# A change to a kernel

A Trainium2 kernel in raw Bass. Each change is traced through the code before it is run; then its result is given, and at the end why.

## The inputs

From the reference program:

~~~python
kernel_name = 'mk_gps_d2_gnn_r8_3b41a7'
~~~

The reference program's inputs, by name, type and shape:

~~~text
x: float32 [1250, 512]
src: int32 [20000]
dst: int32 [20000]
L0_gnn_W_self: float32 [512, 512]
L0_gnn_W_neigh: float32 [512, 512]
L0_gnn_bias: float32 [512]
L0_gnn_gamma: float32 [512]
L0_gnn_beta: float32 [512]
L0_mix_W_v: float32 [512, 512]
L0_mix_W_theta: float32 [512, 512]
L0_ffn_Wq: float32 [512, 1024]
L0_ffn_bq: float32 [1024]
L0_ffn_keys: float32 [8, 2, 256, 64]
L0_ffn_w_down: float32 [65536, 512]
L0_ffn_w_up: float32 [65536, 512]
L1_gnn_W_qkv: float32 [1536, 512]
L1_gnn_b_qkv: float32 [1536]
L1_gnn_W_ff: float32 [512, 512]
L1_gnn_b_ff: float32 [512]
L1_mix_w_qkv: float32 [1536, 512]
L1_mix_w_out: float32 [512, 512]
L1_mix_b_out: float32 [512]
L1_ffn_gw1: float32 [512, 256]
L1_ffn_gb1: float32 [256]
L1_ffn_gw2: float32 [256, 8]
L1_ffn_gb2: float32 [8]
L1_ffn_we1: float32 [8, 512, 1024]
L1_ffn_be1: float32 [8, 1024]
L1_ffn_we2: float32 [8, 1024, 512]
L1_ffn_be2: float32 [8, 512]
~~~

## The kernel

This version passes the check below. Parts that the changes do not touch are left out, as marked.

~~~python
from contextlib import ExitStack
import concourse.bass as bass
from concourse import mybir
F32 = mybir.dt.float32
F32R = mybir.dt.float32r
BF16 = mybir.dt.bfloat16
F16 = mybir.dt.float16
I32 = mybir.dt.int32
U32 = mybir.dt.uint32
U16 = mybir.dt.uint16
ALU = mybir.AluOpType
ACT = mybir.ActivationFunctionType
AX = mybir.AxisListType.X
P = 128
N = 1250
NT = -(-N // P)
NP = NT * P
TAIL = N - (NT - 1) * P
D = 512
KC = D // P
# ... lines 21 to 24 left out
HEADS = 8
NKEYS = 256
TOPK = 8
EXP = 8
HID = 1024
HC = HID // P
SPLIT = 4
# ... lines 32 to 34 left out
class Core:
    def __init__(self, nc, ctx, ins, out):
        self.nc, self.ctx, self.ins, self.out = nc, ctx, ins, out
        self.x = ctx.enter_context(nc.sbuf_tensor("x_rows", [P, NT, D], F32))
        self.xnT = ctx.enter_context(nc.sbuf_tensor("xnT", [P, KC, NP], F32))
        self.ident = ctx.enter_context(nc.sbuf_tensor("ident", [P, P], F32))
        self.shares = nc.dram_tensor("edge_shares", (NT, P, NT, P), F32, kind="Internal").ap()
# ... lines 42 to 47 stand in the diff
        self.live = []
        self.stage, self.passed = 0, None
    def sem(self, name):
        self.live.append(self.nc.alloc_semaphore(name=name))
        return self.live[-1]
    def end_stage(self):
        self.nc.clear_and_free_semaphores(self.live)
        self.live, self.passed = [], None
        self.nc.all_engine_barrier()
class RowStats:
    def __init__(self, c, st, tag):
        sb = lambda n, s: st.enter_context(c.nc.sbuf_tensor(tag + n, s, F32))
        self.c, self.stats, self.mv, self.rstd = c, sb("stats", [P, NT, 6]), sb("mv", [P, NT, 2]), sb("rstd", [P, NT])
        self.root = sb("root", [P, NT])
        self.s_mv, self.s_root = c.sem(tag + "moments"), c.sem(tag + "root")
    def moments(self, dve, part):
        lo, hi = ((0, SPLIT), (SPLIT, NT))[part]
        for t in range(lo, hi):
            dve.bn_stats(self.stats[:, t, :], self.c.x[:, t, :])
        dve.drain()
        for t in range(lo, hi):
            dve.bn_aggr(self.mv[:, t, :], self.stats[:, t, :])
        dve.drain()
        dve.tensor_scalar(self.rstd[:, lo:hi], self.mv[:, lo:hi, 1], EPS, None, ALU.add).then_inc(self.s_mv, 1)
        dve.wait_ge(self.s_root, part + 1)
        dve.reciprocal(self.rstd[:, lo:hi], self.root[:, lo:hi])
        dve.drain()
    def roots(self, act):
        for part, (lo, hi) in enumerate(((0, SPLIT), (SPLIT, NT))):
            act.wait_ge(self.s_mv, part + 1)
            act.activation(self.root[:, lo:hi], self.rstd[:, lo:hi], ACT.Sqrt).then_inc(self.s_root, 1)
    def normalise(self, dve, t, dst):
        one = bass.ds(t, 1)
        return dve.tensor_scalar(dst, self.c.x[:, one, :], self.mv[:, one, 0], self.rstd[:, one], ALU.subtract, ALU.mult)
# ... lines 82 to 89 left out
def stage_prepare(c, keep, ahead):
    nc, ins = c.nc, c.ins
    neigh, kv = keep
    ws, keys, bias, gamma = ahead
    with ExitStack() as st:
        sb = lambda n, s, d=F32: st.enter_context(nc.sbuf_tensor(n, s, d))
# ... lines 96 to 105 left out
        row = sb("row", [1, 6, NT * NG], F16)
# ... lines 107 to 109 left out
        node_i, node_id = sb("node_i", [P, NP], I32), sb("node_id", [P, NP], F16)
        zero = sb("zero", [P, D], BF16)
        hot_dst, hot_src = sb("hot_dst", [EC, 2, 4, P], BF16), sb("hot_src", [EC, 2, 4, NP], BF16)
        cnt16, mask, share, shareT = sb("cnt16", [P, 2, NP], U16), sb("mask", [P, 2, NP], BF16), sb("share", [P, NP]), sb("shareT", [P, NT, P])
        deg, rdeg, unlinked = sb("deg", [P, 2]), sb("rdeg", [P, 2]), sb("unlinked", [P, 1])
        psB, psT = ps("psB", [P, 6, D]), ps("psT", [P, 2, D])
        names = ("tail", "x0", "x", "edges_in", "w", "ahead", "id0", "id", "ones", "zero", "const", "edge_f", "ends", "edge_tr",
                 "edges", "bounds", "rows", "tr", "tdone", "gram", "gout", "flip", "flipped", "bar", "sum", "mm", "ev", "mean", "near", "nout",
# ... lines 118 to 124 left out
        def _(sp):
            sp.dma_start(edge_i[:, 0, :], ins["src"].rearrange("(g e) -> g e", g=NG)).then_inc(s["edges_in"], 16)
            sp.dma_start(edge_i[:, 1, :], ins["dst"].rearrange("(g e) -> g e", g=NG)).then_inc(s["edges_in"], 16)
            for name, lo, hi in (("x0", 0, SPLIT), ("x", SPLIT, NT - 1)):
                sp.dma_start(c.x[:, lo:hi, :], ins["x"][lo * P:hi * P, :].rearrange("(t p) d -> p t d", p=P)).then_inc(s[name], 16)
            sp.wait_ge(s["tail"], 1)
            sp.dma_start(c.x[0:TAIL, NT - 1, :], ins["x"][(NT - 1) * P:N, :]).then_inc(s["x"], 16)
            for w, name in ((wv, "W_vT"), (wth, "W_thetaT"), (wn, "W_neighT")):
                sp.dma_start(w[:, :, :], ins[name].rearrange("(k p) n -> p k n", p=P)).then_inc(s["w"], 16)
            sp.dma_start(beta[:, :], ins["beta"].partition_broadcast(P)).then_inc(s["w"], 16)
            sp.dma_start(ws[:, :, :], ins["W_selfT"].rearrange("(k p) n -> p k n", p=P)).then_inc(s["ahead"], 16)
            for dst, name in ((bias, "bias"), (gamma, "gamma")):
# ... lines 137 to 142 stand in the diff
                    sp.wait_ge(s["cnt_out"], j * 2 + (b + 1))
                    sp.dma_start(c.counts[bass.ds(t, 1), :, :].rearrange("a p n -> p (a n)"), cnt16[:, b, :]).then_inc(s[f"stored{b}"], 16)
                    sp.wait_ge(s["masked"], j * 2 + (b + 1))
                    sp.dma_start(c.masks[bass.ds(t, 1), :, :].rearrange("a p n -> p (a n)"), mask[:, b, :]).then_inc(s[f"stored{b}"], 16)
                    wait_alone(c, sp, s["turned_out"], j * 6 + (3 * b + 3))
                    sp.dma_start(c.shares[bass.ds(t, 1), :, :, :].rearrange("u p a n -> p (u a) n"), shareT[:, :, :]).then_inc(s["kept"], 16)
# ... lines 149 to 155 stand in the diff
            pool.wait_ge(s["tail"], 1)
            pool.memset(c.ident[:, :], 0.0).then_inc(s["id0"], 1)
            pool.wait_ge(s["id0"], 1)
            pool.affine_select(out=c.ident[:, :], in_=c.ident[:, :], compare_op=ALU.not_equal, fill=1.0,
                               base=0, pattern=[[-1, P]], channel_multiplier=1).then_inc(s["id"], 1)
            pool.memset(ones[:, :], 1.0).then_inc(s["ones"], 1)
            pool.memset(zero[:, :], 0.0).then_inc(s["zero"], 1)
            pool.iota(group_i[:, :], pattern=[[1, NG]], base=0, channel_multiplier=0).then_inc(s["const"], 1)
            pool.iota(tile_i[:, :], pattern=[[P, NT]], base=0, channel_multiplier=0).then_inc(s["const"], 1)
            pool.iota(node_i[:, :], pattern=[[1, NP]], base=0, channel_multiplier=0).then_inc(s["const"], 1)
# ... lines 166 to 171 left out
        def _(dve):
# ... lines 173 to 178 left out
            dve.memset(edges[:, :, NG:2 * NG], -2.0 * NP)
# ... lines 180 to 187 left out
            norm.moments(dve, 0)
# ... lines 189 to 191 left out
            norm.moments(dve, 1)
# ... lines 193 to 197 left out
            dve.tensor_scalar(tile_hi[:, :], tile_lo[:, :], float(P - 1), None, ALU.add)
# ... lines 199 to 202 left out
            dve.tensor_tensor(r[2], r[0], r[1], ALU.mult)
            dve.drain()
            dve.scalar_tensor_tensor(out=r[0], in0=r[2], scalar=-1000.0, in1=gid, op0=ALU.mult, op1=ALU.add)
            dve.scalar_tensor_tensor(out=r[1], in0=gid, scalar=1.0, in1=r[2], op0=ALU.add, op1=ALU.mult)
# ... lines 207 to 210 left out
            dve.tensor_scalar(bounds_f[:, 2, :], bounds_f[:, 0, :], 0.0, 1000.0, ALU.is_lt, ALU.mult)
            dve.drain()
            dve.tensor_tensor(bounds_f[:, 0, :], bounds_f[:, 0, :], bounds_f[:, 2, :], ALU.add)
# ... lines 214 to 216 left out
            dve.tensor_scalar(many_u[:, :], bounds_f[:, 3, :], 1.0, 1.0, ALU.max, ALU.add)
# ... lines 218 to 220 left out
            dve.wait_ge(s["tdone"], NT)
            dve.tensor_reduce(xsum[:, :], c.xnT[:, :, :], AX, ALU.add)
            dve.wait_ge(s["ones"], 1)
            dve.drain()
            for k in range(KC):
                bar = dve.tensor_scalar(xbar[:, k, :], ones[:, :], xsum[:, k:k + 1], 1.0 / N, ALU.mult, ALU.mult)
# ... lines 227 to 229 left out
            dve.tensor_tensor(beta[:, :], beta[:, :], psT[:, 1, :], ALU.add).then_inc(s["mean"], 1)
            dve.drain()
            dve.tensor_tensor(c.x[:, :, :], c.x[:, :, :], beta[:, :].unsqueeze(1).to_broadcast([P, NT, D]), ALU.add)
# ... lines 233 to 236 left out
            def one_hots(t, b):
# ... lines 238 to 243 left out
                with dve.Fori(0, many) as i:
                    for j in range(4):
                        at = bass.ds(first + i * 2 + j // 2, 1)
                        dve.wait_ge(s[f"hot_free{b}"], (before + i) * 4 + (j + 1))
                        dve.tensor_scalar(hot_dst[:, b, j, :], node_id[0:EC, 0:P], shifted[:, j % 2, at], None, ALU.is_equal)
                        dve.tensor_scalar(hot_src[:, b, j, :], node_id[0:EC, :], edges[:, j % 2, at], None,
# ... lines 250 to 265 left out
        def _(act):
            norm.roots(act)
            with act.Fori(0, NT // 2) as j:
                for b in range(2):
                    wait_alone(c, act, s["tr"], j * 2 + (b + 1))
                    act.activation(c.xnT[:, :, column(j * 2 + b)], psT[:, b, :].rearrange("p (k n) -> p k n", k=KC),
                                   ACT.Copy).then_inc(s["tdone"], 1)
# ... lines 273 to 278 left out
            for i in range(2 * KC):
                act.wait_ge(s["mm"], i + 1)
                dst, m, scale = (m1, KC - 1 - i, 1.0) if i < KC else (kv, i - KC, 1.0 / (N * D ** 0.5))
                act.activation(dst[:, m, :], psB[:, 4 + i % 2, :], ACT.Copy, scale=scale).then_inc(s["ev"], 1)
# ... lines 283 to 290 left out
            def counts(t, b):
# ... lines 292 to 295 left out
                act.activation(cnt16[:, b, :], C2[b][:, 0:NP], ACT.Copy, accum_out=deg[:, b:b + 1]).then_inc(s["cnt_out"], 1)
                act.activation(mask[:, b, :], C2[b][:, 0:NP], ACT.Relu, bias=unlinked[:, :], scale=NEG).then_inc(s["masked"], 1)
            def shares(t, b):
# ... lines 299 to 301 left out
                act.activation(share[:, :], cnt16[:, b, :], ACT.Copy, scale=rdeg[:, b:b + 1]).then_inc(s["share"], 1)
# ... lines 303 to 318 left out
        def _(pe):
            pe.wait_ge(s["id"], 1)
            pe.wait_ge(s["edge_f"], 1)
            for a in range(4):
                pe.transpose(psT[0:EC, 0, a * NG:(a + 1) * NG], edge_f[:, a // 2, a % 2 * EC:(a % 2 + 1) * EC],
                             c.ident[0:NG, 0:NG])
            pe.wait_ge(s["ends"], 1)
            for a in range(2):
                mm = pe.matmul(psT[0:1, 1, a * NG:(a + 1) * NG], ends[:, a:a + 1], c.ident[0:NG, 0:NG], start=True, stop=True)
# ... lines 328 to 330 left out
            def tile(t, b, first):
                pe.wait_ge(s["rows"], t + 1)
                if not first:
                    pe.wait_ge(s["tdone"], t - 1)
                for k in range(KC):
                    mm = pe.transpose(psT[:, b, k * P:(k + 1) * P], rows[:, b, k * P:(k + 1) * P], c.ident[:, :])
# ... lines 337 to 347 left out
            pe.wait_ge(s["tdone"], NT)
            pe.wait_ge(s["gout"], KC)
            for n in (3, 2, 1):
                for m in range(n):
                    mm = pe.transpose(FLIP[n][:, m * P:(m + 1) * P], gram[:, m, n * P:(n + 1) * P], c.ident[:, :])
# ... lines 353 to 396 left out
            def turn(t):
                pe.wait_ge(s["share"], t + 1)
                for g in range(3):
                    pe.wait_ge(s["turned_out"], t * 3 + (g - 1) if g else t * 3)
                    for a in range(4 * g, min(4 * g + 4, NT)):
                        mm = pe.transpose(psT[:, g % 2, a % 4 * P:(a % 4 + 1) * P], share[:, a * P:(a + 1) * P], c.ident[:, :])
# ... lines 403 to 409 left out
            turn(NT - 2)
            turn(NT - 1)
            pe.wait_ge(s["masked"], NT)
            for t in range(NT):
                if t >= 2:
                    pe.wait_ge(s["nout"], t - 1)
# ... lines 416 to 422 stand in the diff
    nc, ins = c.nc, c.ins
    neigh, kv = keep
    ws, keys, bias, gamma = ahead
# ... lines 426 to 432 stand in the diff
        stats1, mv1, rstd1, root1 = sb("stats1", [P, 6]), sb("mv1", [P, 2]), sb("rstd1", [P, 1]), sb("root1", [P, 1])
        coming, xT = sb("coming", [P, 2, D]), sb("xT", [P, KC, P])
        qz = sb("qz", [P, 2, P])
        product = sb("product", [P, D])
        diag = sb("diag", [P, 2 * TOPK, P])
        top, top_at = sb("top", [P, 2, 2, TOPK]), sb("top_at", [P, 2, 2, TOPK], U32)
        pairs, best = sb("pairs", [P, 2, TOPK, TOPK]), sb("best", [P, HEADS, TOPK])
        best_at, side = sb("best_at", [P, 2, TOPK], U32), sb("side", [P, 2, 2, TOPK], U32)
        pick, chosen = sb("pick", [P, 4, TOPK, TOPK]), sb("chosen", [P, 4, TOPK])
        number_i, number = sb("number_i", [P, TOPK], I32), sb("number", [P, TOPK])
        rows_at = sb("rows_at", [P, HEADS, TOPK], U32)
# ... lines 444 to 462 stand in the diff
            pool.iota(number_i[:, :], pattern=[[1, TOPK]], base=0, channel_multiplier=0).then_inc(s["number0"], 1)
            pool.wait_ge(s["number0"], 1)
            pool.tensor_copy(number[:, :], number_i[:, :]).then_inc(s["number"], 1)
            for t in range(NT):
                for h in range(HEADS):
                    if h % 2 == 0:
                        pool.wait_ge(s["found"], t * STEPS + h // 2 + 1)
                    for k in range(TOPK):
                        nth = (t * HEADS + h) * TOPK + k
# ... lines 472 to 478 stand in the diff
            for b in range(2):
                for i in range(2):
                    dve.max(top[:, i, b, :], psS[:, i, NKEYS * b:NKEYS * (b + 1)])
            dve.drain()
            for b in range(2):
                for i in range(2):
                    find = dve.max_index(top_at[:, i, b, :], top[:, i, b, :], psS[:, i, NKEYS * b:NKEYS * (b + 1)])
            find.then_inc(s["scored"], 1)
        def choose(dve, q):
            h = q % STEPS * 2
            dve.tensor_tensor(pairs[:, :, :, :], top[:, 0, :, :].unsqueeze(3).to_broadcast([P, 2, TOPK, TOPK]),
                              top[:, 1, :, :].unsqueeze(2).to_broadcast([P, 2, TOPK, TOPK]), ALU.add)
# ... lines 491 to 495 left out
            dve.tensor_scalar(lowest[:, h:h + 2], best[:, h:h + 2, 0], -1.0, None, ALU.mult).then_inc(s["best"], 1)
# ... lines 497 to 500 left out
            dve.tensor_scalar(side[:, 1, :, :], best_at[:, :, :], TOPK - 1, None, ALU.bitwise_and)
            dve.drain()
            dve.tensor_tensor(pick[:, :, :, :].rearrange("p a k n -> p (a k) n"),
                              side[:, :, :, :].rearrange("p i b k -> p (i b k)").unsqueeze(2).to_broadcast([P, 4 * TOPK, TOPK]),
                              number[:, :].unsqueeze(1).to_broadcast([P, 4 * TOPK, TOPK]), ALU.is_equal)
            dve.drain()
            dve.tensor_tensor(pick[:, :, :, :], pick[:, :, :, :],
                              top_at[:, :, :, :].rearrange("p i b n -> p (i b) n").unsqueeze(2).to_broadcast([P, 4, TOPK, TOPK]),
                              ALU.mult)
            dve.drain()
            dve.tensor_reduce(chosen[:, :, :], pick[:, :, :, :], AX, ALU.add)
            dve.drain()
            dve.scalar_tensor_tensor(out=rows_at[:, h:h + 2, :], in0=chosen[:, 0:2, :], scalar=float(NKEYS), in1=chosen[:, 2:4, :],
                                     op0=ALU.mult, op1=ALU.add).then_inc(s["found"], 1)
        def shares_of(dve, q):
            h = q % STEPS * 2
            dve.wait_ge(s["soft"], 2 * q + 2)
            dve.reciprocal(rtotal[:, :], total[:, h:h + 2])
            dve.drain()
            dve.tensor_tensor(part[:, :, :], expo[:, h:h + 2, :], rtotal[:, :].unsqueeze(2).to_broadcast([P, 2, TOPK]), ALU.mult)
        def use(dve, t, h):
            b = h % 2
            for k in range(TOPK):
# ... lines 524 to 530 stand in the diff
            dve.tensor_tensor(c.x[:, t, :], c.x[:, t, :], acc[:, :], ALU.add).then_inc(s["x2"], 1)
        def layer_sum(dve, u):
            dve.wait_ge(s["layer"], u + 1)
            dve.tensor_tensor(h_sum[:, :], psH[:, 1, :], bias[:, :], ALU.add)
            dve.drain()
            dve.bn_stats(stats[:, :], h_sum[:, :])
            dve.drain()
            dve.bn_aggr(mv[:, :], stats[:, :])
            dve.drain()
            dve.tensor_scalar(rstd[:, :], mv[:, 1:2], EPS, None, ALU.add).then_inc(s["moments"], 1)
        def layer_norm(dve, u):
            dve.scalar_tensor_tensor(out=product[:, :], in0=h_sum[:, :], scalar=mv[:, 0:1], in1=gamma[:, :],
                                     op0=ALU.subtract, op1=ALU.mult)
            dve.tensor_tensor(c.x[:, u, :], c.x[:, u, :], psH[:, 0, :], ALU.add).then_inc(s["x1"], 1)
            dve.wait_ge(s["root"], u + 1)
            dve.reciprocal(rstd[:, :], root[:, :])
            dve.drain()
            dve.scalar_tensor_tensor(out=c.x[:, u, :], in0=product[:, :], scalar=rstd[:, 0:1], in1=c.x[:, u, :],
                                     op0=ALU.mult, op1=ALU.add)
# ... lines 550 to 554 left out
            dve.tensor_scalar(rstd1[:, :], mv1[:, 1:2], EPS, None, ALU.add).then_inc(s["moments1"], 1)
        def next_rows(dve, u):
            dve.wait_ge(s["root1"], u + 1)
            dve.reciprocal(rstd1[:, :], root1[:, :])
            dve.drain()
            dve.tensor_scalar(coming[:, u % 2, :], c.x[:, u, :], mv1[:, 0:1], rstd1[:, 0:1],
                              ALU.subtract, ALU.mult).then_inc(s["coming"], 1)
        @block.vector
        def _(dve):
# ... lines 564 to 566 left out
            dve.wait_ge(s["number"], 1)
# ... lines 568 to 594 left out
        def _(act):
# ... lines 596 to 606 left out
            def layer_root(u):
                act.wait_ge(s["moments"], u + 1)
                act.activation(root[:, :], rstd[:, :], ACT.Sqrt).then_inc(s["root"], 1)
            def x1_root(u):
                act.wait_ge(s["moments1"], u + 1)
                act.activation(root1[:, :], rstd1[:, :], ACT.Sqrt).then_inc(s["root1"], 1)
            def turned_rows(u):
                act.wait_ge(s["tr"], u + 1)
                act.activation(xT[:, :, :], psT[:, :].rearrange("p (k n) -> p k n", k=KC), ACT.Copy).then_inc(s["xT"], 1)
            def diagonals(t, h):
                for k in range(TOPK):
                    act.wait_ge(s["inner"], (t * HEADS + h) * TOPK + k + 1)
                    act.activation(diag[:, h % 2 * TOPK + k, :], c.ident[:, :], ACT.Relu,
                                   scale=inner[:, h % 2, k:k + 1]).then_inc(s["diag"], 1)
            layer_root(0)
            x1_root(0)
            act.wait_ge(s["w"], 32)
            turned_rows(0)
            for b in range(2):
                queries(0, b)
            for q in range(2):
                for b in range(2):
                    queries(q + 1, b)
                soften(q)
            layer_root(1)
            for q in range(last_pair + 1):
# ... lines 633 to 638 left out
                diagonals(t, 2 * j + 1)
                if q + 3 <= last_pair:
                    queries(q + 3, 1)
                if j == 0 and t + 1 < NT:
                    turned_rows(t + 1)
                if q + 2 <= last_pair:
                    soften(q + 2)
# ... lines 646 to 658 stand in the diff
                        pe.wait_ge(s["share_in"], u * 16 + 16)
                    mm = pe.matmul(psH[:, 1, :], share[:, a, :], neigh[:, a, :], start=False, stop=a == NT - 1)
            if hi == PRODUCTS:
                mm.then_inc(s["layer"], 1)
        def project(pe, q, b):
            h = q % STEPS * 2 + b
# ... lines 665 to 679 left out
        def turn_rows(pe, u):
            pe.wait_ge(s["coming"], u + 1)
            for k in range(KC):
                mm = pe.transpose(psT[:, k * P:(k + 1) * P], coming[:, u % 2, k * P:(k + 1) * P], c.ident[:, :])
            mm.then_inc(s["tr"], 1)
        def accumulate(pe, t, h):
# ... lines 686 to 692 stand in the diff
            layer(pe, 0, 0, PRODUCTS)
            pe.wait_ge(s["w"], 32)
            turn_rows(pe, 0)
            pe.wait_ge(s["xT"], 1)
            for b in range(2):
                project(pe, 0, b)
# ... lines 699 to 702 left out
            layer(pe, 1, 0, PRODUCTS)
            for q in range(last_pair + 1):
# ... lines 705 to 714 left out
                if j and t + 2 < NT:
                    layer(pe, t + 2, (j - 1) * 6, (j - 1) * 6 + 3)
# ... lines 717 to 721 left out
                if j and t + 2 < NT:
                    layer(pe, t + 2, (j - 1) * 6 + 3, j * 6)
def layer0(c):
    with ExitStack() as st:
        sb = lambda n, s: st.enter_context(c.nc.sbuf_tensor(n, s, F32))
        keep = sb("neigh", [P, NT, D]), sb("kv", [P, KC, D])
        ahead = sb("ws", [P, KC, D]), sb("keys", [P, HEADS, NKEYS]), sb("bias", [P, D]), sb("gamma", [P, D])
        stage_prepare(c, keep, ahead)
        c.end_stage()
        stage_layer0(c, keep, ahead)
        c.end_stage()
PAIRS = HEADS // 2
def chunked(w):
    return w.rearrange("(k p) n -> p k n", p=P)
def transposed_norm(c, tag, ahead):
    nc = c.nc
    with ExitStack() as st:
        norm = RowStats(c, st, tag)
        rows = st.enter_context(nc.sbuf_tensor(tag + "rows", [P, 2, D], F32))
        psT = st.enter_context(nc.psum_tensor(tag + "psT", [P, 2, D], F32))
        s_rows, s_tr, s_out, s_ahead = (c.sem(tag + n) for n in ("rows_ready", "turned", "stored", "ahead"))
        block = st.enter_context(nc.Block())
        @block.sync
        def _(sp):
            for dst, src in ahead:
                sp.dma_start(dst, src).then_inc(s_ahead, 16)
            sp.wait_ge(s_ahead, 16 * len(ahead))
        @block.vector
        def _(dve):
            norm.moments(dve, 0)
            for b in range(2):
                norm.normalise(dve, b, rows[:, b, :]).then_inc(s_rows, 1)
            norm.moments(dve, 1)
# ... lines 755 to 759 left out
        def _(pe):
            pe.sem_inc(s_tr, 1)
            pe.sem_inc(s_out, 1)
            with pe.Fori(0, NT // 2) as j:
                for b in range(2):
                    pe.wait_ge(s_rows, j * 2 + (b + 1))
                    pe.wait_ge(s_out, j * 2 + b)
                    for k in range(KC):
                        mm = pe.transpose(psT[:, b, k * P:(k + 1) * P], rows[:, b, k * P:(k + 1) * P], c.ident[:, :])
                    mm.then_inc(s_tr, 1)
        @block.scalar
        def _(act):
            norm.roots(act)
            with act.Fori(0, NT // 2) as j:
                for b in range(2):
                    wait_alone(c, act, s_tr, j * 2 + (b + 2))
                    act.activation(c.xnT[:, :, column(j * 2 + b)], psT[:, b, :].rearrange("p (k n) -> p k n", k=KC),
                                   ACT.Copy).then_inc(s_out, 1)
def stage_token_mix(c, mix, weights, ahead):
    nc, ins = c.nc, c.ins
    with ExitStack() as st:
        sb = lambda n, s, d=F32: st.enter_context(nc.sbuf_tensor("t_" + n, s, d))
# ... lines 782 to 784 left out
        kT = sb("kT", [P, 2, NP])
# ... lines 786 to 795 left out
        def _(sp):
            for dst, src in ahead:
                sp.dma_start(dst, src).then_inc(s["ahead"], 16)
            sp.wait_ge(s["ahead"], 16 * len(ahead))
        @block.gpsimd
        def _(pool):
            pool.memset(kq[:, :, :], 0.0).then_inc(s["kq0"], 1)
            pool.memset(kT[:, :, N:NP], 0.0).then_inc(s["pad"], 1)
        @block.tensor
        def _(pe):
# ... lines 806 to 838 left out
            for m in range(PAIRS):
                if m >= 2:
                    pe.wait_ge(s["zout"], m - 1)
                pe.transpose(psM[:, 0:P], kq[:, m, :], c.ident[:, :]).then_inc(s["z"], 1)
# ... lines 843 to 854 left out
        def _(dve):
            dve.wait_ge(s["kq0"], 1)
            dve.wait_ge(s["pad"], 1)
            for t in range(NT):
# ... lines 859 to 869 left out
                dve.tensor_tensor(heads(q[:, t, :]), heads(qe[:, b, :]), qr[:, :].unsqueeze(2).to_broadcast([P, HEADS, D // HEADS]),
                                  ALU.mult).then_inc(s["qout"], 1)
                dve.drain()
            def lowest(m):
# ... lines 874 to 876 left out
                dve.tensor_scalar(low[:, m:m + 1], low[:, m:m + 1], -1.0, None, ALU.mult).then_inc(s["low"], 1)
            lowest(0)
            for m in range(PAIRS):
# ... lines 880 to 885 left out
                for i in range(2):
                    a = slice(64 * i, 64 * i + 64)
                    dve.tensor_scalar(kq[a, m, a], psM[a, a], rk[a, m:m + 1], None, ALU.mult).then_inc(s["kqout"], 1)
# ... lines 889 to 919 left out
def stage_projections(c, v, w, join_loads):
    nc, ins = c.nc, c.ins
    with ExitStack() as st:
        sb = lambda n, s, d=F32: st.enter_context(nc.sbuf_tensor("p3_" + n, s, d))
# ... lines 924 to 927 left out
        s = {n: c.sem("p3_" + n) for n in ("ahead", "b", "bq8", "made", "full", "split", "kept_0", "kept_1", "v", "vout")}
        block = st.enter_context(nc.Block())
        @block.sync
        def _(sp):
            sp.dma_start(bqk[:, :], ins["b_qkT"]).then_inc(s["b"], 16)
            sp.dma_start(bv[:, :], ins["b_v"].partition_broadcast(P)).then_inc(s["b"], 16)
            for dst, src in join_loads:
                sp.dma_start(dst, src).then_inc(s["ahead"], 16)
# ... lines 936 to 943 left out
            sp.wait_ge(s["ahead"], 16 * len(join_loads))
# ... lines 945 to 961 left out
        def _(act):
            act.wait_ge(s["bq8"], 1)
            for i in range(2 * PAIRS):
# ... lines 965 to 967 left out
                bias, scale = (bq8[:, i:i + 1], -64 ** -0.5) if i < PAIRS else (bqk[:, i:i + 1], 1.0)
                act.activation(full[:, i % 2, :], psP[:, i % 2, :, :].rearrange("p a n -> p (a n)")[:, 0:NP], ACT.Identity,
                               bias=bias, scale=scale).then_inc(s["full"], 1)
        @block.vector
        def _(dve):
            dve.wait_ge(s["b"], 32)
            dve.tensor_scalar(bq8[:, :], bqk[:, 0:PAIRS], -64 ** -0.5, None, ALU.mult).then_inc(s["bq8"], 1)
# ... lines 975 to 982 left out
            for t in range(NT):
                dve.wait_ge(s["v"], t + 1)
                dve.tensor_tensor(v[:, t, :], psV[:, t % 2, :], bv[:, :], ALU.add).then_inc(s["vout"], 1)
def stage_edge_attention(c, v, msg):
    nc = c.nc
    with ExitStack() as st:
        sb = lambda n, s, d=F32: st.enter_context(nc.sbuf_tensor("a_" + n, s, d))
# ... lines 990 to 999 left out
        U, GROUP = 2 * NT, 4
# ... lines 1001 to 1031 left out
        def _(pool):
            pool.memset(prob[:, :, N:NP], 0.0).then_inc(s["pad"], 1)
# ... lines 1034 to 1098 left out
        def _(dve):
# ... lines 1100 to 1102 left out
            def lowest(g, i):
# ... lines 1104 to 1110 left out
                dve.scalar_tensor_tensor(out=low[:, h:h + 1], in0=low[:, h:h + 1], scalar=-0.1 * NEG, in1=low[:, h:h + 1],
                                         op0=ALU.is_lt, op1=ALU.mult).then_inc(s["low"], 1)
            def weigh(g, i):
# ... lines 1114 to 1117 left out
                dve.scalar_tensor_tensor(out=prob[:, h, 0:N], in0=prob[:, h, 0:N], scalar=1.0, in1=cnt[:, b, 0:N],
                                         op0=ALU.min, op1=ALU.mult, accum_out=den[:, i:i + 1]).then_inc(s["weighed"], 1)
# ... lines 1120 to 1136 left out
        def _(act):
            act.sem_inc(s["msg"], 4)
            act.sem_inc(s["exp"], 2)
            def exponent(n, h):
                act.wait_ge(s["turned"], n * 3 + 3)
                act.wait_ge(s["low"], n + 5)
                act.activation(prob[:, h, 0:N], psS[:, h, 0:N], ACT.Exp, bias=low[:, h:h + 1], scale=-1.0).then_inc(s["exp"], 1)
# ... lines 1144 to 1149 left out
            def message(g, i):
                n, at, h = g * GROUP + i, g * 2 + i // 2, i % 2
                if h == 0:
                    act.wait_ge(s["rden"], at + 1)
                wait_alone(c, act, s["sums"], n + 3)
                act.activation(msg[:, bass.ds(at, 1), 64 * h:64 * h + 64].rearrange("p a n -> p (a n)"),
                               psT[:, 0, 2 * P + 64 * h:2 * P + 64 * h + 64], ACT.Copy, scale=rden[:, i:i + 1]).then_inc(s["msg"], 1)
# ... lines 1157 to 1175 left out
def stage_join(c, msg, mix, weights, ahead):
    nc = c.nc
    with ExitStack() as st:
        sb = lambda n, s, d=F32: st.enter_context(nc.sbuf_tensor("j_" + n, s, d))
# ... lines 1180 to 1182 left out
        stats, mv, var, root, rstd = sb("stats", [P, NT, 6]), sb("mv", [P, NT, 2]), sb("var", [P, NT]), sb("root", [P, NT]), sb("rstd", [P, NT])
        psT, psO, psN = ps("psT", [P, 2, D]), ps("psO", [P, 2, D]), ps("psN", [P, 2, D])
        s = {n: c.sem("j_" + n) for n in ("turned", "mT", "out", "sum_out", "var", "root", "rows", "norm_turned", "norm_out",
# ... lines 1186 to 1188 left out
        def _(sp):
            for dst, src in ahead:
                sp.dma_start(dst, src).then_inc(s["ahead"], 16)
# ... lines 1192 to 1196 left out
            sp.wait_ge(s["ahead"], 16 * len(ahead))
        @block.scalar
        def _(act):
            for t in range(NT + 2):
# ... lines 1201 to 1205 left out
                if 1 <= t <= NT:
                    act.wait_ge(s["var"], t)
                    act.activation(root[:, t - 1:t], var[:, t - 1:t], ACT.Sqrt).then_inc(s["root"], 1)
# ... lines 1209 to 1241 left out
        def _(dve):
            dve.tensor_tensor(bff[:, :], bff[:, :], bout[:, :], ALU.add)
            dve.drain()
            for t in range(NT + 1):
                if t < NT:
                    dve.wait_ge(s["out"], t + 1)
                    dve.tensor_tensor(y[:, t % 2, :], psO[:, t % 2, :], bff[:, :], ALU.add).then_inc(s["sum_out"], 1)
# ... lines 1249 to 1255 left out
                    dve.tensor_scalar(var[:, t:t + 1], mv[:, t, 1:2], EPS, None, ALU.add).then_inc(s["var"], 1)
                if t >= 1:
                    u = t - 1
                    dve.wait_ge(s["root"], u + 1)
# ... lines 1260 to 1264 left out
                    dve.tensor_scalar(rows[:, u % 2, :], c.x[:, u, :], mv[:, u, 0:1], rstd[:, u:u + 1],
                                      ALU.subtract, ALU.mult).then_inc(s["rows"], 1)
def stage_attention(c, ahead):
    ins = c.ins
    with ExitStack() as st:
        sb = lambda n, s: st.enter_context(c.nc.sbuf_tensor(n, s, F32))
# ... lines 1271 to 1294 left out
def stage_gate(c, route, weights, ahead):
    nc, ins = c.nc, c.ins
    share, slot_of, slots, first_block, block_count = route
    with ExitStack() as st:
        sb = lambda n, s, d=F32: st.enter_context(nc.sbuf_tensor("r_" + n, s, d))
# ... lines 1300 to 1304 left out
        at, expert_i, expert = sb("at", [P, NT, 8]), sb("expert_i", [P, EXP], I32), sb("expert", [P, EXP])
        gap, second, first, hit = sb("gap", [P, NT]), sb("second", [P, NT]), sb("first", [P, NT]), sb("hit", [P, 2, NT, EXP])
        part, comb = sb("part", [P, 2, NT, EXP]), sb("comb", [P, NT, EXP])
        member, below, ones = sb("member", [P, NT, EXP]), sb("below", [P, P]), sb("ones", [P, P])
        rank, tally, before = sb("rank", [P, NT, EXP]), sb("tally", [P, NT, EXP]), sb("before", [P, NT + 1, EXP])
# ... lines 1310 to 1323 left out
        def _(sp):
# ... lines 1325 to 1327 left out
            for dst, src in ahead:
                sp.dma_start(dst, src).then_inc(s["ahead"], 16)
# ... lines 1330 to 1335 left out
            sp.wait_ge(s["ahead"], 16 * len(ahead))
        @block.gpsimd
        def _(pool):
            pool.iota(expert_i[:, :], pattern=[[1, EXP]], base=0, channel_multiplier=0).then_inc(s["iota"], 1)
            pool.iota(row_id[:, :], pattern=[[P, NT]], base=0, channel_multiplier=1).then_inc(s["iota"], 1)
            pool.iota(spare[:, :], pattern=[[0, BLOCKS]], base=NP - 1, channel_multiplier=0).then_inc(s["iota"], 1)
# ... lines 1342 to 1352 left out
            pool.wait_ge(s["slot"], 1)
# ... lines 1354 to 1389 left out
        def _(act):
            for m in range(2):
                for i, (a, n) in enumerate(CHUNKS):
                    u = 3 * m + i
                    act.wait_ge(s["hidden"], u + 1)
                    act.activation(gT[:, m, a:a + n], psG[:, u % 2, 0:n], ACT.Relu, bias=gb1[:, m:m + 1]).then_inc(s["relu"], 1)
# ... lines 1396 to 1403 left out
        def _(dve):
# ... lines 1405 to 1437 left out
            dve.tensor_tensor(member[:, :, :], hit[:, 0, :, :], hit[:, 1, :, :], ALU.add).then_inc(s["both"], 1)
# ... lines 1439 to 1441 left out
            dve.tensor_tensor(comb[:, :, :], part[:, 0, :, :], part[:, 1, :, :], ALU.add).then_inc(s["comb"], 1)
# ... lines 1443 to 1475 left out
            dve.tensor_copy(slot_of[:, :, :], slot_f[:, :, :]).then_inc(s["slot"], 1)
            for t in range(NT):
                dve.wait_ge(s["bias"], t + 1)
                dve.tensor_tensor(c.x[:, t, :], c.x[:, t, :], psB[:, t % 2, :], ALU.add).then_inc(s["x"], 1)
def stage_expert_layers(c, route, weights):
    nc, ins = c.nc, c.ins
    share, slot_of, slots, first_block, block_count = route
    with ExitStack() as st:
        sb = lambda n, s, d=F32: st.enter_context(nc.sbuf_tensor("e_" + n, s, d))
        ps = lambda n, s: st.enter_context(nc.psum_tensor("e_" + n, s, F32))
        w1, w2, be1 = weights
        at, rows, rowsT = sb("at", [P, 1], U32), sb("rows", [P, D]), sb("rowsT", [P, KC, P])
        hT, y = sb("hT", [P, HC, P]), sb("y", [P, D])
        psT, psU, psY = ps("psT", [P, D]), ps("psU", [P, HC, P]), ps("psY", [P, D])
        s = {n: c.sem("e_" + n) for n in ("w0", "w1", "at", "rows", "turned", "rowsT", "up", "hidden", "gelu", "down", "y", "stored")}
# ... lines 1491 to 1498 left out
        def _(sp):
            def load(e, b):
                sp.dma_start(w1[:, b, :, :], ins["we1"][bass.ds(e, 1), :, :].rearrange("e (k p) n -> p (e k) n", p=P)).then_inc(s[f"w{b}"], 16)
                sp.dma_start(w2[:, b, :, :], ins["we2"][bass.ds(e, 1), :, :].rearrange("e (k p) n -> p (e k) n", p=P)).then_inc(s[f"w{b}"], 16)
# ... lines 1503 to 1510 left out
        def _(pool):
            total = total_of(pool)
            def fetch(n):
                wait_alone(c, pool, s["turned"], n)
                pool.tensor_copy(at[:, :], slots[:, bass.ds(n, 1)]).then_inc(s["at"], 1)
                wait_alone(c, pool, s["at"], n + 1)
                pool.indirect_dma_start(rows[:, :], None, c.norm_rows, bass.IndirectOffsetOnAxis(at[:, 0:1], 0)).then_inc(s["rows"], 16)
# ... lines 1518 to 1520 left out
            pool.tensor_copy(at[:, :], slots[:, 0:1]).then_inc(s["at"], 1)
            pool.wait_ge(s["at"], 1)
            pool.indirect_dma_start(rows[:, :], None, c.norm_rows, bass.IndirectOffsetOnAxis(at[:, 0:1], 0)).then_inc(s["rows"], 16)
# ... lines 1524 to 1586 left out
def stage_combine(c, route):
    nc = c.nc
    share, slot_of, slots, first_block, block_count = route
    depth = 8
    with ExitStack() as st:
# ... lines 1592 to 1596 left out
        def _(pool):
            for t in range(NT):
                for i in range(CHOICES):
# ... lines 1600 to 1602 left out
                    pool.indirect_dma_start(got[0:r, n % depth, :], None, c.slot_rows,
                                            bass.IndirectOffsetOnAxis(slot_of[0:r, i, t:t + 1], 0)).then_inc(s_got[n % depth], 16)
        @block.vector
        def _(dve):
            for t in range(NT):
                for i in range(CHOICES):
# ... lines 1609 to 1611 left out
                    dve.scalar_tensor_tensor(out=c.x[0:r, t, :], in0=got[0:r, n % depth, :], scalar=share[0:r, i, t:t + 1],
                                             in1=c.x[0:r, t, :], op0=ALU.mult, op1=ALU.add).then_inc(s_used, 1)
# ... lines 1614 to 1620 left out
def gate_weights(c, st):
    ins = c.ins
    sb = lambda n, s: st.enter_context(c.nc.sbuf_tensor("x_" + n, s, F32))
# ... lines 1624 to 1627 left out
def stage_experts(c, gate):
    ins = c.ins
    with ExitStack() as st:
        sb = lambda n, s, d: st.enter_context(c.nc.sbuf_tensor("x_" + n, s, d))
# ... lines 1632 to 1670 left out
def kernel(**inputs):
# ... lines 1672 to 1675 left out
    ins = {name: nc.dram_tensor("in_" + name, a.shape, mybir.dt.from_np(a.dtype), kind="ExternalInput").ap()
# ... lines 1677 to 1680 left out
~~~

## The check

Each version is built for the chip and then run in the instruction-level simulator with its race detector on. The run must end, and the outputs must be finite and agree with the reference within bounds. A version can fail by a data race, a semaphore race, a deadlock, NaN or inf, wrong values, a read of memory that it has not written, or a refusal by the build. The simulator fills memory that was never written with NaN and refuses most reads of bytes that still belong to an earlier tile.

## Change 1, to the kernel above

~~~diff
--- before.py
+++ after.py
@@ -42,6 +42,7 @@
         self.qk_parts = nc.dram_tensor("qk_parts", (2 * HEADS, 2, D // HEADS, NP), F32, kind="Internal").ap()
         self.masks = nc.dram_tensor("edge_masks", (NT, P, NP), BF16, kind="Internal").ap()
         self.counts = nc.dram_tensor("edge_counts", (NT, P, NP), U16, kind="Internal").ap()
+        self.xn_turned = nc.dram_tensor("xn_turned", (P, KC, NP), F32, kind="Internal").ap()
         self.norm_rows = nc.dram_tensor("norm_rows", (NP, D), F32, kind="Internal").ap()
         self.slot_list = nc.dram_tensor("slot_list", (BLOCKS * P, 1), U32, kind="Internal").ap()
         self.slot_rows = nc.dram_tensor("slot_rows", (BLOCKS * P, D), F32, kind="Internal").ap()
@@ -137,6 +138,8 @@
                 sp.dma_start(dst[:, :], ins[name].partition_broadcast(P)).then_inc(s["ahead"], 16)
             for i in range(2):
                 sp.dma_start(keys[64 * i:64 * i + 64, :, :], ins["keysT"][i]).then_inc(s["ahead"], 16)
+            sp.wait_ge(s["tdone"], NT)
+            sp.dma_start(c.xn_turned, c.xnT[:, :, :]).then_inc(s["ahead"], 16)
             with sp.Fori(0, NT // 2) as j:
                 for b in range(2):
                     t = j * 2 + b
@@ -149,7 +152,7 @@
             for b in range(2):
                 sp.wait_ge(s[f"stored{b}"], 16 * NT)
             sp.wait_ge(s["kept"], 16 * NT)
-            sp.wait_ge(s["ahead"], 80)
+            sp.wait_ge(s["ahead"], 96)
         @block.gpsimd
         def _(pool):
             pool.memset(c.x[96:P, NT - 1, :], 0.0).then_inc(s["tail"], 1)
@@ -416,7 +419,8 @@
                 for k in range(KC):
                     mm = pe.matmul(psB[:, t % 2, :], c.xnT[:, k, t * P:(t + 1) * P], wn[:, k, :], start=k == 0, stop=k == KC - 1)
                 mm.then_inc(s["near"], 1)
-RING = 16
+OWN_SLOTS = 16
+RING = OWN_SLOTS + KC * NP // (2 * D)
 STEPS = HEADS // 2
 PRODUCTS = 2 * KC + NT
 def stage_layer0(c, keep, ahead):
@@ -426,7 +430,9 @@
     with ExitStack() as st:
         sb = lambda n, s, d=F32: st.enter_context(nc.sbuf_tensor("m_" + n, s, d))
         ps = lambda n, s: st.enter_context(nc.psum_tensor("m_" + n, s, F32))
-        ring = sb("ring", [P, RING, 2 * D])
+        own = sb("ring", [P, OWN_SLOTS, 2 * D])
+        lent = c.xnT.rearrange("p k n -> p (k n)").rearrange("p (r d) -> p r d", d=2 * D)
+        xnT = sb("xnT", [P, 2, KC, P])
         wq, bq = sb("wq", [P, KC, HEADS * P]), sb("bq", [P, HEADS])
         share, h_sum = sb("share", [P, NT, P]), sb("h_sum", [P, D])
         stats, mv, rstd, root = sb("stats", [P, 6]), sb("mv", [P, 2]), sb("rstd", [P, 1]), sb("root", [P, 1])
@@ -444,19 +450,26 @@
         lowest, expo, total = sb("lowest", [P, HEADS]), sb("expo", [P, HEADS, TOPK]), sb("total", [P, HEADS])
         inner, part, rtotal = sb("inner", [P, 2, TOPK]), sb("part", [P, 2, TOPK]), sb("rtotal", [P, 2])
         psT, psQ, psS, acc, psH = ps("psT", [P, D]), ps("psQ", [P, 2, D]), ps("psS", [P, 2, D]), ps("acc", [P, D]), ps("psH", [P, 2, D])
-        names = ("w", "number0", "number", "share_in", "layer", "moments", "root", "x1", "moments1", "root1",
+        names = ("w", "number0", "number", "share_in", "xn0", "xn1", "layer", "moments", "root", "x1", "moments1", "root1",
                  "coming", "tr", "xT", "q", "qT", "score", "scored", "best", "found", "soft", "inner", "diag", "slot_free", "x2")
         s = {n: c.sem("m_" + n) for n in names}
         s_land = [c.sem(f"m_landed{i}") for i in range(RING)]
         block = st.enter_context(nc.Block())
         last_pair = NT * STEPS - 1
+        def slot_of(nth):
+            i = nth % RING
+            return own[:, i, :] if i < OWN_SLOTS else lent[:, i - OWN_SLOTS, :]
         @block.sync
         def _(sp):
+            for t in range(2):
+                sp.dma_start(xnT[:, t, :, :], c.xn_turned[:, :, t * P:(t + 1) * P]).then_inc(s[f"xn{t}"], 16)
             sp.dma_start(share[:, :, :], c.shares[0].rearrange("p a n -> p a n")).then_inc(s["share_in"], 16)
             sp.dma_start(wq[:, :, :], ins["Wq"].rearrange("(k p) n -> p k n", p=P)).then_inc(s["w"], 16)
             sp.dma_start(bq[:, :], ins["bqT"]).then_inc(s["w"], 16)
             for t in range(1, NT):
                 sp.wait_ge(s["layer"], t)
+                if t + 1 < NT:
+                    sp.dma_start(xnT[:, (t + 1) % 2, :, :], c.xn_turned[:, :, (t + 1) * P:(t + 2) * P]).then_inc(s[f"xn{(t + 1) % 2}"], 16)
                 sp.dma_start(share[:, :, :], c.shares[t].rearrange("p a n -> p a n")).then_inc(s["share_in"], 16)
         @block.gpsimd
         def _(pool):
@@ -472,7 +485,7 @@
                         slot = nth % RING
                         if nth >= RING:
                             pool.wait_ge(s["slot_free"], nth - RING + 1)
-                        pool.indirect_dma_start(ring[:, slot, :], None, ins["table"],
+                        pool.indirect_dma_start(slot_of(nth), None, ins["table"],
                                                 bass.IndirectOffsetOnAxis(rows_at[:, h, k:k + 1], 0)).then_inc(s_land[slot], 16)
         def tops(dve, q):
             dve.wait_ge(s["score"], 2 * q + 2)
@@ -524,7 +537,7 @@
                 nth = (t * HEADS + h) * TOPK + k
                 slot = nth % RING
                 dve.wait_ge(s_land[slot], (nth // RING + 1) * 16)
-                dve.tensor_tensor_reduce(ring[:, slot, 0:D], ring[:, slot, 0:D], coming[:, t % 2, :], part[:, b, k:k + 1], 0.0,
+                dve.tensor_tensor_reduce(slot_of(nth)[:, 0:D], slot_of(nth)[:, 0:D], coming[:, t % 2, :], part[:, b, k:k + 1], 0.0,
                                          ALU.mult, ALU.add, inner[:, b, k:k + 1]).then_inc(s["inner"], 1)
         def add_memory(dve, t):
             dve.wait_ge(s["slot_free"], (t + 1) * HEADS * TOPK)
@@ -646,13 +659,15 @@
                 if j == STEPS - 1 and t + 2 < NT:
                     layer_root(t + 2)
         def layer(pe, u, lo, hi):
-            if lo == 0 and u:
-                pe.wait_ge(s["x1"], u)
+            if lo == 0:
+                pe.wait_ge(s[f"xn{u % 2}"], u // 2 * 16 + 16)
+                if u:
+                    pe.wait_ge(s["x1"], u)
             for i in range(lo, hi):
                 if i < KC:
-                    mm = pe.matmul(psH[:, 0, :], c.xnT[:, i, u * P:(u + 1) * P], kv[:, i, :], start=i == 0, stop=i == KC - 1)
+                    mm = pe.matmul(psH[:, 0, :], xnT[:, u % 2, i, :], kv[:, i, :], start=i == 0, stop=i == KC - 1)
                 elif i < 2 * KC:
-                    mm = pe.matmul(psH[:, 1, :], c.xnT[:, i - KC, u * P:(u + 1) * P], ws[:, i - KC, :], start=i == KC, stop=False)
+                    mm = pe.matmul(psH[:, 1, :], xnT[:, u % 2, i - KC, :], ws[:, i - KC, :], start=i == KC, stop=False)
                 else:
                     a = i - 2 * KC
                     if a == 0:
@@ -686,7 +701,7 @@
             for k in range(TOPK):
                 nth = (t * HEADS + h) * TOPK + k
                 pe.wait_ge(s["diag"], nth + 1)
-                pe.matmul(acc[:, :], diag[:, h % 2 * TOPK + k, :], ring[:, nth % RING, D:2 * D],
+                pe.matmul(acc[:, :], diag[:, h % 2 * TOPK + k, :], slot_of(nth)[:, D:2 * D],
                           start=h + k == 0, stop=h * TOPK + k == HEADS * TOPK - 1).then_inc(s["slot_free"], 1)
         @block.tensor
         def _(pe):
~~~

### Trace

1. Hunks in order.
- `Core` gains DRAM `xn_turned` (P, KC, NP) F32.
- `stage_prepare` SP: a wait on `tdone` and a store of `c.xnT` counted on `ahead`; the final `ahead` wait goes from 80 to 96.
- `RING` becomes `OWN_SLOTS + KC * NP // (2 * D)`.
- `stage_layer0`: `ring` becomes `own`, `lent` is a view of `c.xnT`, and a new `xnT` [P, 2, KC, P] appears.
- Semaphores `xn0` and `xn1` are added, `s_land` grows with `RING`, and `slot_of` is new.
- SP loads two tiles of `xn_turned`, then one more per trip.
- Gather, reduce and memory matmul address slots through `slot_of(nth)`.
- `layer` waits on `xn{u % 2}` and reads the new `xnT`.

2. Constants. N = 1250 gives NT = 10 and NP = 1280. KC * NP = 5120 elements and 2 * D = 1024, so 5 slots are lent and RING = 21. The rearrange of [P, 4, 1280] to [P, 5120] to [P, 5, 1024] divides exactly. Each slot is a contiguous 4096-byte run inside its partition row. `i - OWN_SLOTS` spans 0..4, which is in bounds. Dim 0 stays the partition step, as the Trainium skill's SBUF page requires. `c.xnT.rearrange` is called on the tensor object rather than on a slice. The language's own example writes `tensor.rearrange(...)`, so the call is documented, though no printed line of this kernel uses that form on an SBUF tensor. A small residue of doubt remains there.

3. The store in `stage_prepare`. Does it read finished columns? ACT increments `tdone` once per tile, with `for b in range(2)` over `NT // 2` trips: 10 in all. `sp.wait_ge(s["tdone"], NT)` therefore follows the last copy into `c.xnT`. Ten tiles of 128 cover all 1280 columns, so no unwritten pad goes out. PE and DVE only read `c.xnT` after that in the printed lines, and reads beside the DMA's read do not conflict. Shapes are [128, 4, 1280] on both sides, both F32, so SP needs no cast.

4. Can the new SP wait block the stage? Everything that `tdone` needs from SP (`edges_in`, `x0`, `x`) is issued above it. The products SP serves later, `cnt_out`, `masked` and `turned_out`, come from ACT code below the ACT loop that raises `tdone`. ACT reaches 10 without SP's later stores, so there is no cycle.

5. The `ahead` count: ws, bias, gamma and two keys loads make 5 × 16 = 80, and the store makes 96. The wait asks for the full total, so no partial completion of one DMA can stand in for another. The Trainium skill's DMA page says only the full increment means the data landed; `sp.wait_ge(s["ahead"], 96)` requires exactly that before `end_stage` and its barrier. The DRAM bytes are complete before `stage_layer0` loads them, and the store has stopped reading `c.xnT` before a gather can overwrite it.

6. Space in `stage_layer0`, per partition.
- Core: 20480 + 20480 + 512 = 41472.
- Kept and ahead: neigh 20480, kv 8192, ws 8192, keys 8192, bias 2048, gamma 2048, bringing 90624.
- own 65536, wq 16384, bq 32, share 5120, h_sum 2048: 179744.
- Two statistics sets 80, coming 4096, xT 2048, qz 1024, product 2048, diag 8192: 197232.
- The small tensors from `top` to `rtotal` add 3144: 200376.
- New `xnT`: 2 × 4 × 128 × 4 = 4096, giving 204472.
Against about 208 KiB some 8.4 KB remain. Rounding each small tensor up to 32 bytes would not use it. Semaphores in the stage are 26 named plus 21 landed = 47, under the 256 on the core, of which some are reserved.

7. Tile buffers by hand. SP loads tile 0 to half 0 (`xn0` = 16) and tile 1 to half 1 (`xn1` = 16). At t = 1 it waits `layer` ≥ 1 and loads tile 2 to half 0. Are layer 0's reads of that half over? `layer` rises on the last of 18 products, and the Trainium skill's TensorE page says matmuls complete in program order, so the reads at i = 0..7 are done. At t = 5, tile 6 goes to half 0 after `layer` ≥ 5, meaning layer 4, its last user, has finished. At t = 8, tile 9 goes to half 1 after layer 7. At t = 9, `t + 1 < NT` is false.

8. PE's waits. u = 0 asks `xn0` ≥ 16; u = 2 asks 32; u = 9 asks `xn1` ≥ 80, and half 1 receives tiles 1, 3, 5, 7, 9 = 80. Is one semaphore ever shared by two loads in flight? Tile 2's load follows layer 0, whose first act was to wait for tile 0's full 16, so the counts cannot mix. The split calls are `(j - 1) * 6` to `+ 3`, then to `j * 6`; j = 1 gives lo = 0, so each tile meets the wait once, and j = 3 ends at 18 = PRODUCTS. Layer t + 1 needs tile t + 1, which needs only `layer` ≥ t - 1 to be issued; no circular wait arises. The last load is waited for by PE, so none outlives the stage.

9. Operands in `layer`: `xnT[:, u % 2, i, :]` is [128, 128] F32, unit step, the same columns that `c.xnT[:, i, u * P:(u + 1) * P]` held. The source slice [128, 4, 128] matches the destination.

10. Ring reuse. Fetches 0..20 go without a wait, gated only by `found`. nth = 21 takes slot 0 and waits `slot_free` ≥ 1, raised by the matmul of nth 0. nth = 300 takes slot 6 (own) and waits 280, the matmul of 279, which also used slot 6. nth = 639 takes slot 9 and waits 619, the matmul of 618, again slot 9. DVE's in-place write to 0:D precedes `inner`, then ACT's `diag`, then that matmul, so it is ordered as well. Landing counts: 300 // 21 = 14, so DVE waits 240, the fifteenth fetch of slot 6.

11. Lent bytes. The first gather into `c.xnT` is nth = 16. Does any printed layer-0 instruction still read `c.xnT`? Both former readers now take `xnT`. Stage 1's last reads feed `near`, and `neigh` is filled from them before the barrier. Each gather writes all 1024 columns before DVE or PE reads the slot. After the stage, `transposed_norm` rewrites `c.xnT` behind `end_stage`, and `add_memory` has waited for `slot_free` up to 640.

12. `rows_at` with a deeper ring: Pool may issue further ahead, but the index words of a pair are rewritten only by the pair four later. DVE's `use` waits for each gather's landing. The loop ordering `choose` against `use` is left out (568 to 594), and the change does not touch it. Landing before rewriting does not depend on ring depth.

13. Weighing. No fault was found. The riskiest new access is the gather into `c.xnT` at slots 16..20. It is closed by `sp.wait_ge(s["ahead"], 96)` with the barrier, and by `pool.wait_ge(s["slot_free"], nth - RING + 1)` on reuse. The residue is the rearrange on the tensor object and unseen readers. The forecast is a pass.

Verdict before the run: it passes the check (chance of passing: 88 in 100).

### Result

The version failed with a data race.

~~~text
RaceCondition: Single-core race (core 0)
WRITE(m_inner) without proper synchronization with prior op READ(m_inner) which is Activation instruction #134, but this WRITE is only synchronized with Activation instructions through #133.
Prior Instruction I-7052 : ACT Activation wait:S[m_inner]>=17 out=[dt.float32@m_diag_set:[[2048, 128], [1, 128]]] in=[dt.float32@ident_set:[[128, 128], [1, 128]], 0, dt.float32@m_inner_set:[[16, 128], [1, 1]], 0] func=ActivationFunctionType.Relu  update:S[m_diag]++1
Current Instruction I-4243 : DVE TENSOR_TENSOR_REDUCE wait:S[m_landed11]>=32 out=[dt.float32@m_ring_set+11264:[[16384, 128], [1, 512]], dt.float32@m_inner_set:[[16, 128], [1, 1]]] in=[dt.float32@m_ring_set+11264:[[16384, 128], [1, 512]], dt.float32@m_coming_set:[[1024, 128], [1, 512]], 0, dt.float32@m_part_set:[[16, 128], [1, 1]]] isa_opcode=174 verify=True op_name=TENSOR_TENSOR_REDUCE rd1_en=True subdim=0 shape=CustomDveShape.TTSS imm2=0.0 row=1 perf_max=0 stateful=False 
~~~

## Trying a fix

I-4243 is the reduce of nth = 32: `m_landed11` at 32 means 21 + 11. It writes `inner[:, 0, 0]`. I-7052 waits `m_inner` >= 17, so it is the `diag` activation of nth = 16, reading that same word. `inner` and `diag` repeat after 2 * TOPK = 16 fetches. With RING = 16, the landing of nth implied `slot_free` >= nth - 15, hence the matmul and activation of nth - 16. The new `RING = OWN_SLOTS + KC * NP // (2 * D)` is 21, so Pool waits only for `slot_free` >= 12 here. The same slip hits ACT rewriting `diag` while matmul nth - 16 may read it. A repair must restore distance 16. A DVE wait on `slot_free` in `use` covers both buffers; a wait on `diag` would cover only `inner`.

~~~diff
--- before.py
+++ after.py
@@ -538,4 +538,6 @@
                 slot = nth % RING
                 dve.wait_ge(s_land[slot], (nth // RING + 1) * 16)
+                if nth >= 2 * TOPK:
+                    dve.wait_ge(s["slot_free"], nth - 2 * TOPK + 1)
                 dve.tensor_tensor_reduce(slot_of(nth)[:, 0:D], slot_of(nth)[:, 0:D], coming[:, t % 2, :], part[:, b, k:k + 1], 0.0,
                                          ALU.mult, ALU.add, inner[:, b, k:k + 1]).then_inc(s["inner"], 1)
~~~

At nth = 32 DVE waits `slot_free` >= 17, raised by the matmul of nth = 16 after its activation, so `inner` is free. The activation of nth = 32 waits for this reduce through `inner`, so `diag` is free too. The old ring imposed the same bound through Pool, so no new cycle is expected, and the patch takes no space. The ring keeps its 21 slots. The risk left is another buffer in left-out lines that leaned on distance 16, or a second fault hidden by this one. Chance of passing: 90 in 100.

The patched version passed the check.

The pass confirms that the added `slot_free` wait leaves no race that the check reports and no deadlock; the patched version was not run on a chip. It cures the fault: both 16-deep buffers are ordered again and all 21 slots stay. It gives up reduces running more than 16 products ahead of the memory matmul; gathers may still run 21 ahead. No run reported the `diag` hazard by itself, and the left-out ACT and PE lines may hold another wait that orders it, so that half of the fault is inferred. Restoring distance 16 is also not the only possible repair: `inner` and `diag` could instead be deepened and indexed to match the ring's 21 slots.

## Why change 1 failed

The rule comes from the code and the message: a scratch buffer reused every 16 products needs an order between its last reader and its next writer. Before the change, `pool.wait_ge(s["slot_free"], nth - RING + 1)` together with DVE's wait for the landing gave that order; no printed wait in `use` asked for ACT's read directly. A chip could be harmed: no wait holds DVE's write of `inner` back until ACT has read the old value, so ACT could scale by the later value.

The trace in hindsight. Step 10 stopped short. It followed one product forwards, "DVE's in-place write to 0:D precedes `inner`, then ACT's `diag`, then that matmul", and concluded "so it is ordered as well". That covers the ring slot only. It never asked what keeps the scratch words of one product from being rewritten by a later one.

Step 6 counted the bytes of `diag = sb("diag", [P, 2 * TOPK, P])` and of `inner`, but no step weighed their depth against the old `RING = 16`. Some of the DVE block is left out, so the first failing index could not be fixed beforehand, but the lost chain was visible.

Step 13's "No fault was found" and its choice of the gather into `c.xnT` as the riskiest access fall with it. The sums in steps 2, 6 and 7 and the `xn0` and `xn1` counts in step 8 hold, as do the ring and landing counts in step 10. Step 8 also has a slip: SP loads tile t + 1 after `sp.wait_ge(s["layer"], t)`, so that tile needs `layer` ≥ t and not t - 1. The wait is still only for layers before t, so its finding of no circular wait stands, and the patched version ran to its end.

To carry over. When a ring is deepened, list every other buffer on the same chain of engines that is indexed by the same product number, and check whether its reuse distance was covered only by the old ring's free-slot wait.
